# A change to a kernel

A Trainium2 kernel in raw Bass. Each change is traced through the code before it is run; then its result is given, and at the end why.

## The inputs

From the reference program:

~~~python
kernel_name = 'mk_flamingo_gated_d2_seqx_r8_c0b0f7'
~~~

The reference program's inputs, by name, type and shape:

~~~text
x: float32 [64, 64, 256]
ctx_512: float32 [64, 64, 64]
g_xattn: float32 [2]
g_ffn: float32 [2]
L0_ffn_gate_w: float32 [64, 256]
L0_ffn_gu_w: float32 [64, 128, 256]
L0_ffn_dp_w: float32 [64, 256, 64]
L0_ffn_sh_gate_w: float32 [64, 256]
L0_ffn_sh_up_w: float32 [64, 256]
L0_ffn_sh_down_w: float32 [256, 64]
L0_ffn_sh_gate1_w: float32 [1, 256]
L1_xattn_Wc: float32 [256, 256]
L1_xattn_bc: float32 [256]
L1_ffn_w_fc: float32 [1024, 256]
L1_ffn_w_proj: float32 [256, 1024]
~~~

## The kernel

This version passes the check below. Parts that the changes do not touch are left out, as marked.

~~~python
import numpy as np
import concourse.bass as bass
from concourse import mybir
ALU = mybir.AluOpType
ACT = mybir.ActivationFunctionType
AX = mybir.AxisListType
F32 = mybir.dt.float32
F16 = mybir.dt.float16
BF16 = mybir.dt.bfloat16
I32 = mybir.dt.int32
RMAX = bass.bass_isa.ReduceOp.max
P = 128
B, S, H = 64, 64, 256
# ... lines 14 to 21 left out
KT = H // P
FF = 1024
NF = FF // P
PW = KT * 2 * P + H
SMW = 4 * 64
EW = 3 * H
SW = KT * P + H
EX1 = E + 1
XW = 2 * H
NHALF = 2
HT = NT // NHALF
HTOK = HT * P
TILES = 192
GT = 4
NG = TILES // GT
# ... lines 37 to 52 left out
NKD = 8
# ... lines 54 to 96 left out
def tile_columns():
    at, out = 0, {}
    for name, width in (("tix", TILES), ("t128", TILES), ("thr", HT), ("ebase", 1)):
# ... lines 100 to 102 left out
def tile_table():
# ... lines 104 to 110 left out
    put("thr", np.arange(HT)[None, :] * P)
# ... lines 112 to 124 left out
def inside(t):
    return not known(t) or 0 <= t < NT
def past(t, n):
    return not known(t) or t >= n
def sweep(eng, step, last):
    for t in range(-3, 4):
        step(t, t % NKD)
    with eng.Fori(4, NT - 2 * NKD + 5, NKD) as t:
        for q in range(NKD):
            step(t + q, (4 + q) % NKD)
    for t in range(NT - 4, last + 1):
        step(t, t % NKD)
# ... lines 137 to 149 left out
def flamingo_block(nc, x_in, ctx, ctxT, gates, consts, wpairs, wsmall, wshdown, wc_in, bc_in, wfc_in, wproj_in, out):
    sb = lambda name, shape, dt=F32: nc.alloc_sbuf_tensor(name, shape, dt)
    sem = nc.alloc_semaphore
    cols, CW = const_columns()
    x = sb("x", [P, NT, H])
# ... lines 155 to 158 left out
    KDS = sb("KDS", [P, 2 * NKD, 2 * S])
    KD = [KDS[:, 2 * n:2 * n + 2, :] for n in range(NKD)]
    gate = sb("gate", [P, 4])
    tg = sb("tg", [P, 4])
# ... lines 163 to 197 left out
    ON = [carve([H]) for _ in range(2)]
    ont_at = used[0]
    stage = [(carve([2 * KT, 2, I]), carve([2, H])) for _ in range(2)]
    used[0] = ont_at
    ONT = [carve([KT, P]) for _ in range(2)]
    XD = [carve([H]) for _ in range(2)]
# ... lines 204 to 214 left out
    XN = [carve([H]) for _ in range(2)]
# ... lines 216 to 237 left out
    shared = carve([H])
    cnt, ntw, endc, offc = (carve([NHALF]) for _ in range(4))
    GTC, ntf, ntf128, padf, AT = carve([NHALF, HT]), carve([NHALF], F16), carve([NHALF], F16), carve([NHALF], F16), carve([NHALF, TILES], F16)
# ... lines 241 to 250 left out
    YS = [carve([GT, H]) for _ in range(2)]
# ... lines 252 to 257 left out
    ys = [nc.dram_tensor(f"ys{h}", (YROWS, H), F32, kind="Internal").ap() for h in range(NHALF)]
# ... lines 259 to 262 left out
    YO = [carve([2 * H]) for _ in range(2)]
# ... lines 264 to 268 left out
    WP = fr[:, 10240:10240 + NF * H]
# ... lines 270 to 273 left out
    SLOTS = [[last_kb] + [kept[:, n * 8 * H:(n + 1) * 8 * H] for n in range(2)],
             [last_kb] + [fr[:, 18432 + n * 8 * H:18432 + (n + 1) * 8 * H] for n in range(2)]]
# ... lines 276 to 278 left out
    WP8 = hb[:, 10240:10240 + NF * H].rearrange("p (f h) -> p f h", f=NF)
    H8 = [hb[:, 12288 + 4096 * n:12288 + 4096 * (n + 1)].rearrange("p (f t) -> p f t", f=NF) for n in range(2)]
    bank8 = nc.alloc_psum_tensor("bank", [P, 8 * 512], F32)
    bank = [bank8[:, n * 512:(n + 1) * 512] for n in range(8)]
# ... lines 283 to 317 left out
    names = ("t1_ready", "q_ready", "bias_in", "vd_set", "vd_ready", "k16_ready", "mx_ready", "mx_done", "t2_ready", "q2_ready",
             "sc_ready", "ex_ready", "pv_ready", "pvs_ready", "ot_ready", "rc_done", "on_ready",
             "ont_ready", "onts_ready", "y_ready", "x_done")
    later = ("bias_in", "ont_ready", "onts_ready", "y_ready")
# ... lines 322 to 328 left out
    def tile_x(t):
        return x[:, bass.ds(t, 1), :].rearrange("p a h -> p (a h)") if not known(t) else x[:, t, :]
# ... lines 331 to 346 left out
    def top_at(step, t):
        return len(TOP) * t + TOP.index(step) + 1
    def inner_at(step, t):
        return len(INNER_STEPS) * t + INNER_STEPS.index(step) + 1
    def place_at(step, t):
        return len(PLACE) * t + PLACE.index(step) + 1
    mnames = ("xd", "gu", "sl", "in", "ih", "ih2", "il", "dn", "ye", "ya", "ix", "key", "key8", "wt8", "wt", "cb", "w8")
    M = {n: sem("m_" + n) for n in mnames}
    NGG = NHALF * NG
    fnames = ("tp_ready", "xf_ready", "am_done", "amx", "ams", "abs_ready", "c_done", "sx_ready", "u_done", "x8_ready",
              "wam", "was", "wabs", "wc_done", "wu_done", "w8_ready", "hm_done",
              "hr", "fs", "h_ready", "r_ready", "hs_ready", "hc_done", "hu_done", "h8_ready", "y_ready", "y_done")
    F = {n: sem("f_" + n) for n in fnames}
    with nc.Block() as block:
        def kd_done(t, q, layer):
            nk = LAYERS[layer][0]
            each = 16 * nk // NKD
            before = 0 if layer == 0 else 16 * LAYERS[0][0] * NT // NKD
            return before + each * (t + NKD - q) if known(t) else t * each + (before + each * (NKD - q))
        FILLS = 16 * NHALF * (NPAIR - 1)
        IX_DONE = NHALF + NT + 1
        ADDS = 9
        def got_all(eng, tile):
            for i in range(NSENT):
                eng.wait_ge(got[i], sent_count(i, tile + 1))
        @block.sync
        def _(sp):
# ... lines 374 to 377 left out
            def own_rows(layer):
# ... lines 379 to 381 left out
                for n in range(nk // 2):
                    at = slice(n * rp + 2 * d, n * rp + 2 * d + 2)
                    sp.dma_start(KDS[at], consts[at, a:a + 2 * S].unsqueeze(1).to_broadcast([2, 2 * NKD, 2 * S])).then_inc(d_own, 16)
# ... lines 385 to 400 left out
            def pair(n, dst, done):
                sp.dma_start(dst[0].rearrange("p m e i -> p (m e i)"), wpairs[:, bass.ds(n, 1), 0:KT * 2 * P].rearrange("p a w -> p (a w)")).then_inc(done, 16)
                for half in range(2):
                    sp.dma_start(dst[1][half * I:(half + 1) * I], wpairs[:, bass.ds(n, 1), KT * 2 * P:PW].rearrange("(e i) a w -> i e (a w)", e=2)).then_inc(done, 16)
# ... lines 405 to 426 left out
            sp.wait_ge(A[0]["x_done"], NT)
# ... lines 428 to 435 left out
            for i in range(NSENT):
                sp.wait_ge(sent[i], sent_count(i, HT))
# ... lines 438 to 441 left out
            def rows(g):
                h, a = g // NG, g % NG * GT
                _, v = nc.values_load_multi_w_load_instructions(TAB[0:1, h, 1, a:a + GT], engines=[sp.engine], min_val=0, max_val=XROWS - P,
                                                                skip_runtime_bounds_check_because="the table's rows all lie inside")
                return v
            def fetch(g):
                v = rows(g)
                for q in range(GT):
                    if g >= 2 and q % 2 == 0:
                        sp.wait_ge(R_["tp"], NT + 2 * (g - 2) + q // 2 + 1)
                    sp.dma_start(RAW[g % 2][:, q, :], xs[g // NG][bass.ds(v[q], P), :]).then_inc(d_xr[g % 4], 16)
            def store(g):
                sp.wait_ge(M["ye"], g + 1)
                sp.wait_ge(M["ya"], g + 1)
                a = g % NG * GT * P
                sp.dma_start(ys[g // NG][a:a + GT * P, :].rearrange("(q p) h -> p q h", p=P), YS[g % 2]).then_inc(d_ys[g % 2], 16)
            for g in range(3):
                fetch(g)
            for g in range(NGG + 1):
                if g + 3 == NG:
                    for i in range(NSENT):
                        sp.wait_ge(sent[i], sent_count(i, NT))
                if g + 3 < NGG:
# ... lines 465 to 467 left out
                if g == NG:
# ... lines 469 to 472 left out
                if g == NGG - 1:
                    sp.wait_ge(M["cb"], ADDS * HT)
                    for part in range(2):
                        again(part)
            sp.wait_ge(M["dn"], NGG)
            sp.wait_ge(M["ye"], NGG)
            sp.wait_ge(M["ya"], NGG)
            for i in range(2):
                sp.wait_ge(d_ys[i], 16 * NGG // 2)
# ... lines 482 to 484 left out
            sp.dma_start(bc, bc_in.rearrange("(a d) -> a d", a=1).to_broadcast([P, H])).then_inc(d_late, 16)
            for t in range(2, NT // 4):
                keys(t, 1)
            with sp.Fori(0, NCH) as c:
                for i in range(2):
                    sp.wait_ge(F["y_done"], 2 * c + i + 1)
                    stand_alone(sp, side_s)
                    sp.dma_start(ov[:, bass.ds(c * TPC + 2 * i, 2), :], YO[i].rearrange("p (a h) -> p a h", h=H)).then_inc(stored[i], 16)
# ... lines 493 to 495 left out
        def _(pool):
# ... lines 497 to 500 left out
            def rstd(t, j, layer):
                n, l = STAT_BASE[layer] + t + 1, LNS[layer]
                pool.wait_ge(l["mv"], n)
                pool.tensor_tensor(ve[:, j, :], mv[:, j, 1:2], epsilon[:, :], ALU.add).then_inc(l["ve"], 1)
                pool.wait_ge(l["ve"], n)
                pool.tensor_tensor(rs[:, j, :], ve[:, j, :], neghalf[:, :], ALU.pow).then_inc(l["rs"], 1)
            def deviations(t, j):
# ... lines 508 to 515 left out
                pool.tensor_tensor(ve[:, at, :], mv[:, at, 1:2], epsilon[:, :].unsqueeze(1).to_broadcast([P, k, 1]), ALU.add).then_inc(ve2, 1)
                pool.wait_ge(ve2, n)
                pool.tensor_tensor(rs[:, at, :], ve[:, at, :], neghalf[:, :].unsqueeze(1).to_broadcast([P, k, 1]), ALU.pow).then_inc(rs2, 1)
            def attention(layer, a):
# ... lines 520 to 524 left out
                else:
                    pool.wait_ge(M["ye"], NGG)
                    pool.wait_ge(M["ya"], NGG)
# ... lines 528 to 536 left out
                def step(t, q):
                    j = q % 2
                    if layer == 0 and inside(t - 1):
                        pool.wait_ge(whi_done, 2 * t)
                        stand_alone(pool, side_v)
                        pool.tensor_tensor(gu_view(t - 1, SW), stage[1 - j][0].rearrange("p m e i -> p e m i"), gu_view(t - 1, 0), ALU.subtract).then_inc(wlo_done, 1)
                    if layer == 0 and inside(t + 3):
                        rstd(t + 3, 1 - j, 0)
                    if layer == 1 and (inside(t + 4) or inside(t - 3)):
                        deviations(t, j)
                    if layer == 1 and inside(t):
                        pool.wait_ge(LNA["out"], STAT_BASE[2] + t + 1)
                        pool.tensor_tensor(tile_x(t), tile_x(t), bcg, ALU.add).then_inc(a["bias_in"], 1)
                    if layer == 0 and inside(t + 1):
                        if known(t) and t in (-1, 2):
                            pool.wait_ge(d_ctx[t > 0], 32)
                        if past(t, 1):
                            pool.wait_ge(a["pv_ready"], t)
                            stand_alone(pool, side_v)
                        pool.tensor_tensor(VD[1 - j].rearrange("p b (n h w) -> p (b n) h w", h=2, w=P // nk)[:, :, :, 0:d],
                                           V[:, bass.ds((t + 1) * 2, 2), :].rearrange("p b (n h d) -> p (b n) h d", h=2, d=d),
                                           ones[:, 0:2].unsqueeze(1).unsqueeze(3).to_broadcast([P, 2 * npair, 2, d]), ALU.mult).then_inc(a["vd_ready"], 1)
                    if layer == 0 and inside(t - 1):
                        pool.wait_ge(wlo_done, 2 * t - 1)
                        stand_alone(pool, side_v)
                        pool.wait_ge(a["vd_ready"], min(t + 2, NT) if known(t) else t + 2)
                        stand_alone(pool, side_v)
                        pool.tensor_tensor(RW[I:P, bass.ds(2 * t - 2, 2), KT * P:SW], stage[1 - j][1][I:P],
                                           RW[I:P, bass.ds(2 * t - 2, 2), KT * P:SW], ALU.subtract).then_inc(wlo_done, 1)
                        pool.wait_ge(wlo_done, 2 * t)
                        stand_alone(pool, side_v)
                if layer == 0:
                    sweep(pool, step, LAST[layer])
                else:
# ... lines 571 to 584 stand in the diff
                    pool.wait_ge(got[n % NSENT], 16 * (n // NSENT))
                if k == 0 and t >= NSLOT:
                    pool.wait_ge(M["cb"], ADDS * (t - NSLOT + 1))
                pool.indirect_dma_start(SLOTS[t // HT][t % NSLOT][:, k * H:(k + 1) * H], None, ys[t // HT],
                                        bass.IndirectOffsetOnAxis(ap=idx[:, t, k:k + 1], axis=0)).then_inc(got[n % NSENT], 16)
            attention(0, A[0])
            pool.wait_ge(A[0]["x_done"], NT)
            for t in range(0, NT, LNB):
                n, l = STAT_BASE[1] + t + LNB, LNS[1]
                pool.wait_ge(l["mv"], n)
                pool.tensor_tensor(ver[:, t:t + LNB, :], mvr[:, t:t + LNB, 1:2], epsilon[:, :].unsqueeze(1).to_broadcast([P, LNB, 1]), ALU.add).then_inc(l["ve"], LNB)
                pool.wait_ge(l["ve"], n)
                pool.tensor_tensor(rsr[:, t:t + LNB, :], ver[:, t:t + LNB, :], neghalf[:, :].unsqueeze(1).to_broadcast([P, LNB, 1]), ALU.pow).then_inc(l["rs"], LNB)
            for t in range(NT):
                pool.wait_ge(R_["lo"], t + 1)
                pool.wait_ge(R_["place"], place_at("index", t))
                for n in range(t * 8, t * 8 + 8):
                    if n >= NSENT:
                        pool.wait_ge(sent[n % NSENT], 16 * (n // NSENT))
                    pool.indirect_dma_start(xs[t // HT], bass.IndirectOffsetOnAxis(ap=at_row[:, t, n % 8:n % 8 + 1], axis=0), ROW[t % NROW], None).then_inc(sent[n % NSENT], 16)
            for i in range(NSENT):
                pool.wait_ge(sent[i], sent_count(i, NT))
            pool.wait_ge(M["wt"], 1)
            pool.memset(KDS[:, :, :].rearrange("p b t -> p (b t)"), 0.0).then_inc(kd_zero, 1)
            pool.wait_ge(M["ix"], IX_DONE)
            for i in range(2):
                pool.wait_ge(d_ys[i], 16 * NG // 2)
            for n in range(8 * HT):
                gather(n)
            for i in range(2):
                pool.wait_ge(d_ys[i], 16 * NGG // 2)
# ... lines 616 to 618 left out
            def rounded_x(c, j):
# ... lines 620 to 623 left out
                pool.tensor_tensor(UX[j], UX[j], CX[j], ALU.add).then_inc(F["u_done"], 1)
# ... lines 625 to 631 left out
        def _(act):
# ... lines 633 to 639 left out
            act.activation(tg[:, :], gate[:, :], ACT.Tanh).then_inc(tanh_done, 1)
            def attention(layer, a):
# ... lines 642 to 650 left out
                def step(t, q):
                    j = q % 2
                    if inside(t):
                        for n in range(npair // 2):
                            exps(t, j, n)
                    if inside(t + 2):
                        act.wait_ge(a["t1_ready"], t + 3)
                        act.copy(Q1[j], bank[0].rearrange("p (g s) -> p g s", g=G)).then_inc(a["q_ready"], 1)
                    if inside(t):
                        for n in range(npair // 2, npair):
                            exps(t, j, n)
                    if inside(t - 1):
                        act.wait_ge(a["pv_ready"], t)
                        act.copy(PVS.rearrange("p g (b s) -> p g b s", b=2),
                                 bank[1].rearrange("p (b g s) -> p g b s", b=2, g=G)).then_inc(a["pvs_ready"], 1)
                    if inside(t + 1):
                        act.wait_ge(a["t2_ready"], t + 2)
                        act.copy(Q2[1 - j], bank[0].rearrange("p (g s) -> p g s", g=G)).then_inc(a["q2_ready"], 1)
                    if layer == 1 and inside(t - 2):
                        act.wait_ge(a["ont_ready"], t - 1)
                        act.copy(ONT[j], bank[6][:, 0:H].rearrange("p (k t) -> p k t", k=KT)).then_inc(a["onts_ready"], 1)
                    if layer == 0 and inside(t):
                        if known(t) and t < 2:
                            act.wait_ge(d_stage[t], 48)
                        else:
                            act.wait_ge(d_w, 48 * (t - 1))
                        act.copy(gu_view(t, 0), stage[j][0].rearrange("p m e i -> p e m i")).then_inc(whi_done, 1)
                        act.copy(RW[:, bass.ds(2 * t, 2), KT * P:SW], stage[j][1]).then_inc(whi_done, 1)
                    if layer == 1 and known(t) and t == 3:
                        act.wait_ge(d_ctx[1], 64)
                    if layer == 1 and inside(t + 1):
                        for half in range(2):
                            act.copy(value_blocks(layer, 1 - j, half), value_rows(layer, t + 1, half)).then_inc(a["vd_ready"], 1)
                    if layer == 1 and inside(t - 4):
                        act.wait_ge(F["tp_ready"], t - 3)
                        act.copy(XF[:, :, bass.ds((t - 4) * P, P)], bank[7][:, 0:H].rearrange("p (k t) -> p k t", k=KT)).then_inc(F["xf_ready"], 1)
                    if layer == 1 and known(t) and 0 <= t < 4:
                        weight_magnitudes(t)
                sweep(act, step, LAST[layer])
            attention(0, A[0])
            act.wait_ge(A[0]["x_done"], NT)
# ... lines 692 to 695 left out
            def high(t):
# ... lines 697 to 700 left out
                act.copy(ROW[t % NROW][:, 0:H], XN[t % 2]).then_inc(R_["hi"], 1)
# ... lines 702 to 740 left out
            for g in range(NGG + 1):
                j = g % 2
                if g + 1 < NGG:
                    turned_rows(g + 1)
                if g < NGG:
# ... lines 746 to 789 left out
        def _(dve):
            def stats(t, j, layer):
                n, l = STAT_BASE[layer] + t + 1, LNS[layer]
                dve.bn_stats(st[:, j, :], tile_x(t)).then_inc(l["stats"], 1)
# ... lines 794 to 801 left out
            def biggest(dst, src, done):
                dve.tensor_reduce(dst, src, AX.X, ALU.max, apply_absolute_value=True).then_inc(done, 1)
            def weight_scales(s):
# ... lines 805 to 807 left out
                elif s == 1:
# ... lines 809 to 816 left out
            def quantise(src, inv, cc, uu, n, kind):
# ... lines 818 to 820 left out
                dve.scalar_tensor_tensor(uu, src, inv, cc, ALU.mult, ALU.add).then_inc(F[kind + "u_done"], 1)
# ... lines 822 to 828 left out
            def attention(layer, a):
# ... lines 830 to 836 left out
                else:
                    dve.wait_ge(d_late, 16 * 2)
                    dve.tensor_scalar(bcg, bc, tg[:, 1:2], None, ALU.mult).then_inc(bcg_done, 1)
# ... lines 840 to 858 left out
                def query(t, j, q):
                    norm(t, j, ln, XG[q].rearrange("p g (n w) -> p g n w", n=npair)[:, :, :, 0:2 * d].rearrange("p g n (k d) -> p g n k d", d=d),
                         tile_x(t).rearrange("p (n k g d) -> p g n k d", n=npair, g=G, d=d))
# ... lines 862 to 869 left out
                def first_step(t, q):
# ... lines 871 to 873 left out
                        maxima(t + 1, (q + 1) % NXG, 1)
                    if inside(t - 2):
                        inverse(t - 2)
                    if inside(t + 2):
                        short_keys(t + 2, (q + 2) % NKD)
                    if inside(t + 3):
                        if known(t) and t == -3:
                            dve.wait_ge(d_x[0], 16)
                        if known(t) and t in (1, 3):
                            dve.wait_ge(d_x[(t + 1) // 2], 16)
                        dve.bn_stats(st[:, 1 - j, :], tile_x(t + 3)).then_inc(LNA["stats"], 1)
                    if inside(t - 2):
                        weighted(t - 2, j)
                    if inside(t + 3):
                        dve.wait_ge(LNA["stats"], t + 4)
                        stand_alone(dve, side_v)
                        dve.bn_aggr(mv[:, 1 - j, :], st[:, 1 - j, :]).then_inc(LNA["mv"], 1)
                    if inside(t + 1):
                        maxima(t + 1, (q + 1) % NXG, 2)
                        maxima(t + 1, (q + 1) % NXG, 3)
                    if inside(t - 2):
                        dve.wait_ge(a["on_ready"], t - 1)
                        dve.scalar_tensor_tensor(tile_x(t - 2), ON[j], tg[:, 0:1], tile_x(t - 2), ALU.mult, ALU.add).then_inc(a["x_done"], 1)
                    if inside(t + 3):
                        query(t + 3, 1 - j, (q + 3) % NXG)
                def second_step(t, q):
                    j = q % 2
                    if inside(t + 1):
                        maxima(t + 1, (q + 1) % NXG, 0)
                        maxima(t + 1, (q + 1) % NXG, 1)
# ... lines 904 to 909 stand in the diff
                        dve.wait_ge(rs2, t + 4)
                    if inside(t - 4):
                        if past(t, 6):
                            dve.wait_ge(F["tp_ready"], t - 5)
                        norm(t - 4, 2 + j, 3, XD[j], tile_x(t - 4))
                    if inside(t + 3):
                        query(t + 3, 1 - j, (q + 3) % NXG)
# ... lines 917 to 929 stand in the diff
                    if inside(t + 4):
                        if t + 4 >= HT:
                            dve.wait_ge(M["cb"], ADDS * (t + 5))
                        stats(t + 4, j, ln)
                if layer == 0:
                    sweep(dve, first_step, LAST[layer])
                else:
                    stats(0, 0, ln)
                    for t in range(-3, LAST[layer] + 1):
                        second_step(t, t % NKD)
                        if t < 0:
                            weight_scales((0, 1, 3)[t + 3])
                        elif t < 4:
                            weight_rounding(t)
            attention(0, A[0])
            dve.wait_ge(A[0]["x_done"], NT)
            dve.wait_ge(d_route, 16 * 5)
            dve.tensor_copy(small_h[:, :, 0:E], smf[:, :, 0:E]).then_inc(R_["small"], 1)
            dve.tensor_copy(small_h[:, :, E:E + 1], smf[:, :, E + 2 * I:E + 2 * I + 1]).then_inc(R_["small"], 1)
            dve.wait_ge(R_["small"], 2)
            dve.tensor_tensor(small_l[:, :, 0:E], smf[:, :, 0:E], small_h[:, :, 0:E], ALU.subtract).then_inc(R_["small"], 1)
            dve.tensor_tensor(small_l[:, :, E:E + 1], smf[:, :, E + 2 * I:E + 2 * I + 1], small_h[:, :, E:E + 1], ALU.subtract).then_inc(R_["small"], 1)
            dve.wait_ge(R_["split"], 2)
            dve.tensor_tensor(RW[:, E, SW:EW].rearrange("p (k w) -> p k w", k=KT), smf[:, :, E:E + 2 * I],
                              RW[:, E, 0:KT * P].rearrange("p (k w) -> p k w", k=KT), ALU.subtract).then_inc(R_["split"], 1)
            dve.tensor_tensor(RW[I:P, E, KT * P:SW], shared[I:P], RW[I:P, E, KT * P:SW], ALU.subtract).then_inc(R_["split"], 1)
            def normalise(t):
                if t >= 2:
                    dve.wait_ge(R_["lo"], t - 1)
                l = LNS[1]
                dve.wait_ge(l["rs"], STAT_BASE[1] + t + 1)
                dve.tensor_scalar(XN[t % 2], tile_x(t), mvr[:, t, 0:1], rsr[:, t, :], ALU.subtract, ALU.mult).then_inc(l["out"], 1)
            def low(t):
                dve.wait_ge(R_["hi"], t + 1)
                dve.tensor_tensor(ROW[t % NROW][:, H:2 * H], XN[t % 2], ROW[t % NROW][:, 0:H], ALU.subtract).then_inc(R_["lo"], 1)
            def shared_inner(t):
                dve.wait_ge(R_["sth"], t + 1)
                dve.scalar_tensor_tensor(SGU[0:I], STH[0:I], 1.0, bank[6][0:I, 0:P], ALU.add, ALU.mult).then_inc(R_["inner"], 1)
# ... lines 968 to 977 left out
            def shared_gain(t):
                j = t % 2
                dve.wait_ge(R_["ex"], 2 * t + 2)
                dve.tensor_scalar(sg[j], th[j], 0.25, 0.25, ALU.mult, ALU.add).then_inc(R_["inner"], 1)
            def shared_out(t):
# ... lines 983 to 985 left out
                dve.tensor_scalar(sg[j], sg[j], tg[:, 2:3], None, ALU.mult).then_inc(R_["xadd"], 1)
                dve.wait_ge(R_["xadd"], 2 * t + 1)
                dve.scalar_tensor_tensor(tile_x(t), bank[7][:, 0:H], sg[j], tile_x(t), ALU.mult, ALU.add).then_inc(R_["xadd"], 1)
            def top(t):
# ... lines 990 to 1009 left out
                before = rcv("base") if t % HT == 0 else SUM[j]
                dve.tensor_tensor(SUM[1 - j], before, MK[j], ALU.add).then_inc(R_["top"], 1)
            def places(t):
# ... lines 1013 to 1016 left out
                if t % HT == HT - 1:
                    dve.tensor_tensor(cnt[0:E, t // HT:t // HT + 1], bank[4 + j][0:E, E:E + 1], tcv("ebase")[0:E], ALU.subtract).then_inc(R_["cn"], 1)
                dve.scalar_tensor_tensor(P1[:, t, :], bank[4 + j][:, 0:E], 1.0, MK[j], ALU.add, ALU.mult).then_inc(R_["place"], 1)
# ... lines 1020 to 1022 left out
                dve.tensor_scalar(at_row[:, t, :], p8[j], -1.0, None, ALU.add).then_inc(R_["place"], 1)
            for t in range(NT):
                n, l = STAT_BASE[1] + t + 1, LNS[1]
                dve.bn_stats(st[:, t % 4, :], tile_x(t)).then_inc(l["stats"], 1)
# ... lines 1027 to 1046 left out
            dve.tensor_reduce(ntw[0:E], GTC[0:E], AX.X, ALU.add).then_inc(R_["table"], 1)
# ... lines 1048 to 1065 left out
            for h in range(NHALF):
                dve.scalar_tensor_tensor(RO[0:1, h, :], bank[7][0:1, h * TILES:(h + 1) * TILES], -1.0, tcv("t128")[0:1], ALU.mult, ALU.add).then_inc(R_["table"], 1)
# ... lines 1068 to 1070 left out
            dve.scalar_tensor_tensor(RO[0:1], est, float(RS), RO[0:1], ALU.mult, ALU.add).then_inc(R_["table"], 1)
            dve.wait_ge(R_["table"], 4 * NHALF + 10)
            dve.tensor_scalar(TAB[0:1, :, 1, :], RO[0:1], float(E * RS), None, ALU.min).then_inc(R_["table"], 1)
            def own_places(h):
                own = P1[:, h * HT:(h + 1) * HT, :]
                dve.scalar_tensor_tensor(own, OFF[:, h:h + 1, :].to_broadcast([P, HT, E]), float(P), own, ALU.mult, ALU.add).then_inc(M["ix"], 1)
# ... lines 1077 to 1079 left out
            def own_index():
                dve.wait_ge(M["ix"], NHALF + NT)
                dve.wait_ge(d_fill, FILLS)
                dve.tensor_scalar(idx[:, :, :], P8, -1.0, None, ALU.add).then_inc(M["ix"], 1)
            def keys_of(n):
# ... lines 1085 to 1090 left out
                dve.scalar_tensor_tensor(KA, u, 0.125, EB, ALU.mult, ALU.add).then_inc(M["key"], 1)
# ... lines 1092 to 1098 left out
                dve.scalar_tensor_tensor(KB, KB, 2.0 ** 17, EB, ALU.mult, ALU.add).then_inc(M["key"], 1)
# ... lines 1100 to 1108 left out
            def shares(n):
                step = 2 ** 23 + 2 ** 22
                if n == 0:
                    dve.wait_ge(M["key8"], NT // 2)
                    dve.tensor_scalar(flat(W8), flat(K8A), float(step), None, ALU.add).then_inc(M["wt8"], 1)
                    dve.wait_ge(M["wt8"], 1)
                    dve.tensor_scalar(flat(W8), flat(W8), float(step), None, ALU.subtract).then_inc(M["wt8"], 1)
                if n == 1:
                    dve.wait_ge(M["wt8"], 2)
                    for i, key in enumerate((K8A, K8B)):
                        dve.scalar_tensor_tensor(flat(key), flat(key), 0.25, flat(W8), ALU.subtract, ALU.subtract).then_inc(M["wt8"], 1)
                if n == 2:
                    dve.wait_ge(M["wt8"], 4)
                    dve.scalar_tensor_tensor(flat(K8A), flat(K8B), 2.0 ** -17, flat(K8A), ALU.mult, ALU.add).then_inc(M["wt8"], 1)
                    dve.wait_ge(M["wt8"], 5)
                    dve.tensor_reduce(SUW, K8A, AX.X, ALU.add).then_inc(M["wt8"], 1)
                if n == 3:
                    dve.wait_ge(M["wt8"], 6)
                    dve.reciprocal(SUW, SUW).then_inc(M["wt8"], 1)
                    dve.wait_ge(M["wt8"], 7)
                    dve.tensor_scalar(SUW, SUW, tg[:, 2:3], None, ALU.mult).then_inc(M["wt8"], 1)
                    dve.wait_ge(M["wt8"], 8)
                    dve.tensor_tensor(W8, K8A, SUW.unsqueeze(2).to_broadcast([P, NT, 8]), ALU.mult).then_inc(M["wt"], 1)
            def beside(g):
                if g < NHALF:
                    own_places(g)
                elif g < NHALF + 8:
                    for t in range(4 * (g - NHALF), 4 * (g - NHALF) + 4):
                        own_first8(t)
                elif g == NHALF + 8:
                    own_index()
                elif 12 <= g < 28:
                    keys_of(g - 12)
# ... lines 1142 to 1160 stand in the diff
                    dve.wait_ge(M["gu"], (g - 1) * GT)
                dve.tensor_copy(XTP[g % 2][:, 2:4], tpm[1]).then_inc(M["xd"], 1)
            turned_rows(0)
            for j in range(2):
                dve.memset(IL[j][I:P].rearrange("p q t -> p (q t)"), 0.0).then_inc(il_zero, 1)
            for g in range(NGG + 1):
                j = g % 2
                if g + 1 < NGG:
                    turned_rows(g + 1)
                if g < NGG:
                    dve.wait_ge(M["gu"], (g + 1) * GT)
                    dve.wait_ge(M["sl"], g + 1)
                    if g >= 2:
                        dve.wait_ge(M["ih"], g - 1)
                        dve.wait_ge(M["il"], g - 1)
                    dve.tensor_tensor(IN[j], gub[j][I:P, :], SL[j], ALU.mult).then_inc(M["in"], 1)
                if g >= 1:
                    i = g - 1
                    dve.wait_ge(M["dn"], i + 1)
                    if i >= 2:
                        dve.wait_ge(d_ys[i % 2], 16 * (i // 2))
                    dve.tensor_copy(YS[i % 2][:, 0:2, :], yb[i % 2][0]).then_inc(M["ye"], 1)
                if g < NGG:
                    dve.wait_ge(M["ih"], g + 1)
                    if g >= 2:
                        dve.wait_ge(M["dn"], g - 1)
# ... lines 1187 to 1195 stand in the diff
            dve.wait_ge(F["am_done"], NT)
            biggest(FS[:, 0:1], AM[:, :], F["am_done"])
            dve.wait_ge(F["amx"], 3)
            dve.tensor_scalar(FS[:, 8:9], FS[:, 3:4], 1.0 / FP8_MAX, 1e-6, ALU.mult, ALU.max).then_inc(F["ams"], 1)
            dve.wait_ge(F["ams"], 1)
            dve.reciprocal(FS[:, 11:12], FS[:, 8:9]).then_inc(F["ams"], 1)
            dve.wait_ge(F["ams"], 2)
            dve.tensor_scalar(FS[:, 17:18], FS[:, 11:12], GRID, None, ALU.mult).then_inc(F["ams"], 1)
            dve.tensor_tensor(FS[:, 16:17], FS[:, 8:9], FS[:, 9:10], ALU.mult).then_inc(F["ams"], 1)
            dve.wait_ge(F["ams"], 4)
            def round_x(c, j):
                both = lambda ap: ap.rearrange("p (k t) -> p k t", k=KT)
                if past(c, 2):
                    dve.wait_ge(F["x8_ready"], c - 1)
                if known(c) and c == 0:
                    quantise(XF[:, :, 0:CH], FS[:, 11:12], both(CX[j]), both(UX[j]), c, "")
                    dve.wait_ge(F["u_done"], 1)
                    dve.tensor_tensor(X8[:, :, 0:CH], both(UX[j]), both(CX[j]), ALU.subtract).then_inc(F["x8_ready"], 1)
                else:
                    dve.wait_ge(F["abs_ready"], c + 1)
                    dve.tensor_scalar(CX[j], CX[j], FLOOR, None, ALU.max).then_inc(F["c_done"], 1)
            def first_pass(c, j):
                if not known(c) or c + 1 < NCH:
                    round_x(c + 1, 1 - j)
                for half in range(2):
                    n = 2 * c + half
                    dve.wait_ge(F["h_ready"], n + 1)
                    dve.tensor_reduce(HM[:, bass.ds(n, 1)], bank8[:, half * FGRP * CH:(half + 1) * FGRP * CH], AX.X, ALU.max).then_inc(F["hm_done"], 1)
            round_x(0, 0)
            tiles(dve, NCH, first_pass, 2)
# ... lines 1226 to 1237 left out
            dve.tensor_scalar(FS[:, 23:24], FS[:, 15:16], tg[:, 3:4], None, ALU.mult).then_inc(F["ams"], 1)
            dve.wait_ge(F["ams"], 9)
            def rounding(c, j):
                for f in range(NF):
# ... lines 1242 to 1246 left out
                    if f == 0 and past(c, 2):
                        dve.wait_ge(F["y_ready"], (c - 1) * 2)
# ... lines 1249 to 1252 left out
            def finish(c, j):
                for i in range(2):
                    dve.wait_ge(F["y_ready"], 2 * c + i + 1)
                    if past(c, 1):
                        dve.wait_ge(stored[i], 16 * c)
                    dve.scalar_tensor_tensor(YO[i], bank[4 + 2 * j + i][:, :], FS[:, 23:24],
                                             x[:, bass.ds(c * TPC + 2 * i, 2), :].rearrange("p a h -> p (a h)"),
                                             ALU.mult, ALU.add).then_inc(F["y_done"], 1)
# ... lines 1261 to 1263 left out
        def _(pe):
            def attention(layer, a):
# ... lines 1266 to 1270 left out
                def maxima(t, j, gp):
# ... lines 1272 to 1275 left out
                    for g in range(2 * gpu):
                        for b in range(2):
                            for r in range(2):
                                rows = slice(r * 64, (r + 1) * 64)
                                last[r] = pe.matmul(bank[2 + r][b * S:(b + 1) * S, g * hk * S:(g + 1) * hk * S],
                                                    Q1[j][rows, gp * 2 * gpu + g, b * S:(b + 1) * S], K16[j][rows, b, 0:hk * S],
# ... lines 1282 to 1284 left out
                def scores(t, q):
# ... lines 1286 to 1288 left out
                    for b in range(2):
                        for n in range(npair):
                            rows = slice(n * rp, (n + 1) * rp)
                            mm = pe.matmul(bank[4 + n][:, b * 256:(b + 1) * 256], KD[q][rows, b, :], Q2[q % 2][rows, :, b * S:(b + 1) * S],
# ... lines 1293 to 1306 left out
                def step(t, q):
# ... lines 1308 to 1334 left out
                    if inside(t - 2) and layer == 1:
                        pe.wait_ge(a["on_ready"], t - 1)
                        if past(t, 3):
                            pe.wait_ge(a["x_done"], t - 2)
# ... lines 1339 to 1345 left out
                    if inside(t - 2) and layer == 1:
                        pe.wait_ge(a["onts_ready"], t - 1)
                        for k in range(KT):
                            mm = pe.matmul(bank[6][:, H:2 * H], ONT[j][:, k, :], wc[:, k, :], start=(k == 0), stop=(k == KT - 1))
                        mm.then_inc(a["y_ready"], 1)
# ... lines 1351 to 1361 left out
                sweep(pe, step, LAST[layer])
            attention(0, A[0])
            pe.wait_ge(A[0]["x_done"], NT)
# ... lines 1365 to 1372 left out
            def ranks(t):
# ... lines 1374 to 1378 left out
                mm = pe.matmul(bank[4 + j][:, 0:E], rcv("ones"), rcv("base") if t % HT == 0 else SUM[j], start=False, stop=True)
                if t % HT == HT - 1:
# ... lines 1381 to 1403 left out
            def shared_down(t):
# ... lines 1405 to 1409 left out
                pe.matmul(bank[7][:, 0:H], SIH, w0, start=True, stop=False)
                pe.matmul(bank[7][:, 0:H], SIL[0:I], w0[0:I], start=False, stop=True).then_inc(R_["sdn"], 1)
# ... lines 1412 to 1438 left out
            def experts(g):
                h, a = g // NG, g % NG * GT
                _, v = nc.values_load_multi_w_load_instructions(TAB[0:1, h, 0, a:a + GT], engines=[pe.engine], min_val=0, max_val=E - 1,
                                                                skip_runtime_bounds_check_because="the table holds 0 to E - 1 alone")
                return v
# ... lines 1444 to 1448 left out
                if g >= 1 and q == 2:
                    pe.wait_ge(M["xd"], g)
                for m in range(2 * KT):
                    mm = pe.transpose(tpm[q // 2][:, q % 2, m, :], RAW[g % 2][:, q, m * P:(m + 1) * P], rcv("ident"))
                if q % 2:
                    mm.then_inc(R_["tp"], 1)
            def gate_up(g, q, v):
                j = g % 2
                if q == 0:
                    if g >= 2:
                        pe.wait_ge(M["in"], g - 1)
                    pe.wait_ge(R_["xt"], NT + g + 1)
                if q == 2:
                    pe.wait_ge(M["xd"], g + 1)
                wx = RW[:, bass.ds(v[q], 1), :].rearrange("p a w -> p (a w)")
                split(gub[j][:, q * P:(q + 1) * P], lambda a, w, k: wx[:, w * SW + k * P:w * SW + (k + 1) * P],
                      lambda a, w, k: XTP[j][:, q, a * KT + k, :]).then_inc(M["gu"], 1)
            def down(g, v):
                j = g % 2
                if g == 0:
                    pe.wait_ge(il_zero, 2)
                pe.wait_ge(M["il"], g + 1)
                pe.wait_ge(M["ih2"], g + 1)
                for q in range(GT):
                    if g >= 2 and q == 0:
                        pe.wait_ge(M["ye"], g - 1)
                    if g >= 2 and q == 2:
                        pe.wait_ge(M["ya"], g - 1)
                    wx = RW[:, bass.ds(v[q], 1), KT * P:SW].rearrange("p a w -> p (a w)")
                    o = yb[j][q // 2][:, q % 2, :]
# ... lines 1479 to 1496 stand in the diff
            pe.wait_ge(F["w8_ready"], 4)
            def hidden(c, f, at):
                for k in range(KT):
                    mm = pe.matmul(bank[at][:, :], WF8[:, k, f * P:(f + 1) * P], X8[:, k, bass.ds(c * CH, CH)],
                                   start=(k == 0), stop=(k == KT - 1))
                return mm
            def first_pass(c, j):
                pe.wait_ge(F["x8_ready"], c + 1)
                for f in range(NF):
                    if f % FGRP == 0 and past(c, 1):
                        pe.wait_ge(F["hm_done"], 2 * c + f // FGRP - 1)
                    mm = hidden(c, f, f)
                    if f % FGRP == FGRP - 1:
                        mm.then_inc(F["h_ready"], 1)
            def product(j, i, f):
                return pe.matmul(bank[4 + 2 * j + i // 2][:, (i % 2) * H:(i % 2 + 1) * H], H8[j][:, f, i * P:(i + 1) * P], WP8[:, f, :],
                                 start=(f == 0), stop=(f == NF - 1))
            def project(c, j):
                pe.wait_ge(F["h8_ready"], (c + 1) * NF)
                if past(c, 2):
                    pe.wait_ge(F["y_done"], 2 * c - 2)
                for i in range(TPC):
                    for f in range(NF):
                        mm = product(j, i, f)
                    if i % 2:
                        mm.then_inc(F["y_ready"], 1)
            def second_pass(c, j):
                for f in range(NF):
                    if past(c, 1) or f >= 4:
                        pe.wait_ge(F["r_ready"], c * NF + f - 3)
# ... lines 1527 to 1538 left out
            for i in (1, 3):
                for f in range(NF):
                    mm = product(j, i, f)
                mm.then_inc(F["y_ready"], 1)
def kernel(**inputs):
# ... lines 1544 to 1550 left out
    dp = a["L0_ffn_dp_w"].reshape(NPAIR, 2, H, I).transpose(1, 3, 0, 2).reshape(P, NPAIR, H)
    small = np.concatenate([by_k(a["L0_ffn_gate_w"]), by_k(a["L0_ffn_sh_gate_w"]), by_k(a["L0_ffn_sh_up_w"]),
                            by_k(np.broadcast_to(a["L0_ffn_sh_gate1_w"], (E, H)))], axis=2)
    arrays = {
        "x": a["x"].reshape(B * S, H),
# ... lines 1556 to 1566 left out
        "wproj": a["L1_ffn_w_proj"].T.reshape(NF, P, H).transpose(1, 0, 2).reshape(P, NF * H),
# ... lines 1568 to 1574 left out
    out = nc.dram_tensor("out", (B * S, H), F32, kind="ExternalOutput").ap()
# ... lines 1576 to 1578 left out
    return r.results[0]["out"].reshape(B, S, H)
~~~

## The check

Each version is built for the chip and then run in the instruction-level simulator with its race detector on. The run must end, and the outputs must be finite and agree with the reference within bounds. A version can fail by a data race, a semaphore race, a deadlock, NaN or inf, wrong values, a read of memory that it has not written, or a refusal by the build. The simulator fills memory that was never written with NaN and refuses most reads of bytes that still belong to an earlier tile.

## Change 1, to the kernel above

~~~diff
--- before.py
+++ after.py
@@ -571,14 +571,16 @@
                     for t in range(-3, LAST[layer] + 1):
                         if t == -3:
                             deviations(t - 1, 0)
-                        for n in range(9 * (t + 3) // 2, min(9 * (t + 4) // 2, 8 * HT)):
+                        step(t, t % NKD)
+                        for n in range(asked(t), asked(t + 1)):
                             gather(8 * HT + n)
-                        step(t, t % NKD)
                         if t == -2:
                             pool.wait_ge(F["wam"], 2)
                             pool.partition_all_reduce(FS[:, 4:6], FS[:, 1:3], P, RMAX).then_inc(F["amx"], 1)
                         if t == NT - 1:
                             pool.partition_all_reduce(FS[:, 14:15], FS[:, 1:2], P, RMAX).then_inc(F["amx"], 1)
+            def asked(t):
+                return 22 * (t + 3) // 3 if t < 0 else min(22 + 106 * t // 25, 8 * HT)
             def gather(n):
                 t, k = n // 8, n % 8
                 if n >= NSENT:
@@ -904,6 +906,10 @@
                     if inside(t - 2):
                         inverse(t - 2)
                         weighted(t - 2, j)
+                    if inside(t - 3):
+                        dve.wait_ge(a["y_ready"], t - 2)
+                        dve.wait_ge(a["bias_in"], t - 2)
+                        dve.scalar_tensor_tensor(tile_x(t - 3), bank[6][:, H:2 * H], tg[:, 1:2], tile_x(t - 3), ALU.mult, ALU.add).then_inc(a["x_done"], 1)
                     if inside(t + 2):
                         short_keys(t + 2, (q + 2) % NKD)
                     if t + 4 >= 1 and (inside(t + 3) or inside(t - 4)):
@@ -917,13 +923,8 @@
                     if inside(t - 4):
                         dve.wait_ge(LND["out"], t - 3)
                         dve.tensor_reduce(AM[:, bass.ds(t - 4, 1)], XD[j], AX.X, ALU.max, apply_absolute_value=True).then_inc(F["am_done"], 1)
-                    if inside(t - 2):
-                        dve.wait_ge(a["y_ready"], t - 1)
-                        dve.wait_ge(a["bias_in"], t - 1)
-                        dve.scalar_tensor_tensor(tile_x(t - 2), bank[6][:, H:2 * H], tg[:, 1:2], tile_x(t - 2), ALU.mult, ALU.add).then_inc(a["x_done"], 1)
-                    for i in range(HT):
-                        if t == (8 * i + 7) * 2 // 9 - 1:
-                            combine(HT + i)
+                    for m in range(*(min(max((t + 2 + z) * 91 // 18, 0), ADDS * HT) for z in range(2))):
+                        combine(HT + m // ADDS, m % ADDS)
                     if inside(t - 3):
                         dve.wait_ge(a["x_done"], t - 2)
                         stats(t - 3, 3 - j, 3)
@@ -1142,19 +1143,21 @@
                     keys_first8(g - 12)
                 elif 28 <= g < 32:
                     shares(g - 28)
-            def combine(t):
+            def combine(t, n):
                 w = (W8 if t < HT else W8L)[:, t, :]
                 rows = SLOTS[t // HT][t % NSLOT].rearrange("p (k h) -> p k h", k=8)
                 done = ADDS * t
-                got_all(dve, t)
-                dve.tensor_scalar(rows[:, 0, :], rows[:, 0, :], w[:, 0:1], None, ALU.mult).then_inc(M["cb"], 1)
-                for k in range(1, 8):
-                    if k >= 2:
-                        dve.wait_ge(M["cb"], done + k - 1)
-                    acc = tile_x(t) if k % 2 else rows[:, 0, :]
-                    dve.scalar_tensor_tensor(acc, rows[:, k, :], w[:, k:k + 1], acc, ALU.mult, ALU.add).then_inc(M["cb"], 1)
-                dve.wait_ge(M["cb"], done + 8)
-                dve.tensor_tensor(tile_x(t), tile_x(t), rows[:, 0, :], ALU.add).then_inc(M["cb"], 1)
+                if n == 0:
+                    got_all(dve, t)
+                    dve.tensor_scalar(rows[:, 0, :], rows[:, 0, :], w[:, 0:1], None, ALU.mult).then_inc(M["cb"], 1)
+                elif n < 8:
+                    if n >= 2:
+                        dve.wait_ge(M["cb"], done + n - 1)
+                    acc = tile_x(t) if n % 2 else rows[:, 0, :]
+                    dve.scalar_tensor_tensor(acc, rows[:, n, :], w[:, n:n + 1], acc, ALU.mult, ALU.add).then_inc(M["cb"], 1)
+                else:
+                    dve.wait_ge(M["cb"], done + 8)
+                    dve.tensor_tensor(tile_x(t), tile_x(t), rows[:, 0, :], ALU.add).then_inc(M["cb"], 1)
             def turned_rows(g):
                 dve.wait_ge(R_["tp"], NT + 2 * g + 2)
                 if g >= 2:
@@ -1187,9 +1190,8 @@
                     dve.tensor_copy(IH[j][I:P], IH[j][0:I]).then_inc(M["ih2"], 1)
                     dve.tensor_tensor(IL[j][0:I], IN[j].rearrange("p (q t) -> p q t", q=GT), IH[j][0:I], ALU.subtract).then_inc(M["il"], 1)
                 beside(g)
-                for t in range(HT):
-                    if g == NG + 6 + 5 * t // 2:
-                        combine(t)
+                for m in range(*(min(max((g - NG - 6 + z) * 7 // 2, 0), ADDS * HT) for z in range(2))):
+                    combine(m // ADDS, m % ADDS)
             dve.wait_ge(M["dn"], NGG)
             dve.tensor_copy(W8L, W8).then_inc(M["w8"], 1)
             attention(1, A[1])
@@ -1479,18 +1481,20 @@
                     pe.matmul(o, IH[j][:, q, :], wx, start=True, stop=False)
                     mm = pe.matmul(o, IL[j][:, q, :], wx, start=False, stop=True)
                 mm.then_inc(M["dn"], 1)
-            held = [None, None]
+            held = [None, None, None]
+            held[0] = experts(0)
             for q in range(GT):
                 turn_rows(0, q)
             for g in range(NGG + 1):
                 if g < NGG:
-                    held[g % 2] = experts(g)
                     for q in range(GT):
-                        gate_up(g, q, held[g % 2])
+                        gate_up(g, q, held[g % 3])
                         if g + 1 < NGG:
                             turn_rows(g + 1, q)
+                if g + 1 < NGG:
+                    held[(g + 1) % 3] = experts(g + 1)
                 if g >= 1:
-                    down(g - 1, held[(g - 1) % 2])
+                    down(g - 1, held[(g - 1) % 3])
             pe.wait_ge(M["ye"], NGG)
             pe.wait_ge(M["ya"], NGG)
             attention(1, A[1])
~~~

### Trace

1. The diff, hunk by hunk.
 - Pool, layer 1 loop: `step(t, ...)` now runs before the gathers of that trip, and gather counts come from `asked`. This touches `got`, `SLOTS`, `idx` and `M["cb"]`.
 - DVE `second_step`: the `x_done` update moves from tile t-2 to tile t-3 and to an earlier place. It touches `bank[6][:, H:2*H]`, `tile_x`, `y_ready` and `bias_in`.
 - DVE: whole-tile `combine(HT + i)` becomes single additions `combine(HT + m // ADDS, m % ADDS)`.
 - `combine` takes a second argument n, and its nine operations become three branches.
 - DVE, expert loop: the first half's combine is also spread by m.
 - PE: `held` has three entries, and `experts(g + 1)` is loaded before `down(g - 1)`.

2. Sizes. B*S = 4096 tokens give NT = 32 tiles of P = 128, so HT = 16, 8*HT = 128 and ADDS*HT = 144. `SLOTS` lists three slots per half. NG = 48 and NGG = 96.

3. `combine` body. Is any wait lost in the split? n = 0 does `got_all` and the scaling. n = 1 adds row 1 into `tile_x(t)` without a wait, as before. For n = 2..7 the wait is `done + n - 1`, the same number as the old `done + k - 1`. n = 8 waits `done + 8`. Each call increments once, so a tile still adds 9. The operands are the old ones, so legality is unchanged.

4. First-half schedule. m runs from max((g-54)*7//2, 0) to the same at g+1. At g = 54 this is 0..3; at g = 95 it is 143 to min(147, 144), so all 144 are done. SP at g = 95 waits `M["cb"]` >= 144. DVE at g = 95 copies i = 94 and waits `d_ys[0]` >= 16*47, which the store of group 92 completes. `for g in range(3): fetch(g)` and the store calls run ahead of that; the exact store line is left out, but groups up to 92 precede it on any sensible reading. Pool's first-half gathers are followed by waits on `d_ys` and, in `attention(1, A[1])`, on `M["ye"]` and `M["ya"]`, but no first-half gather stands behind those waits. This closes as far as printed.

5. PE registers. `down(g-1)` uses `held[(g-1) % 3]`; the newly filled entry is (g+1) % 3, and `gate_up` used g % 3. These are three different residues. At the last trip g = 96 nothing is loaded and `down(95, held[2])` was filled at g = 94. Could `experts(0)` ahead of `turn_rows(0, q)` read `TAB` too early? The waits just before are among lines left out, so this stays open and carries no verdict.

6. The moved `x_done`. At DVE step t it waits `y_ready` >= t-2, the product of tile t-3, issued by PE at step t-1. PE at step t waits `on_ready` >= t-1 and then `x_done` >= t-2. DVE produces `weighted(t-2)` before the update, and its update needs only PE step t-1, so no circle forms. PE writes bank 6 for tile t-2 only after tile t-3 was read, so no bank collision appears. `stats(t-3)` follows with its own wait `x_done` >= t-2.

7. Second-half additions per DVE step: f(t) = (t+2)*91//18, clipped.
 - t = -3: range(0, 0), empty.
 - t = -2: range(0, 5).
 - t = -1: range(5, 10).
 - t = 1: range(15, 20).
 - t = 12: range(70, 75).
 - t = 26: range(141, 144), the last.

 Does `stats(t + 4)` get its tiles? At t = 12 it waits 9*17 = 153 while 144 + 75 = 219 have been issued. At t = 27 it waits 288 and 288 exist. That part is sound.

8. Second-half gathers per Pool step: asked(-3) = 0, asked(-2) = 22//3 = 7, asked(-1) = 44//3 = 14, asked(0) = 22, asked(1) = 22 + 4 = 26, and asked(25) = 128. So step -3 issues n = 0..6, and step -2 issues n = 7..13 only after `step(-2, ...)`.

9. The first addition, m = 0, falls in DVE step -2. `combine(16, 0)` calls `got_all(dve, 16)`, which waits for `sent_count(i, 17)` on every semaphore. That covers all eight gathers of tile 16, the last being `gather(128 + 7)`. Only seven were issued in Pool step -3. The eighth comes after `step(-2)`.

10. Does Pool's `step(-2)` need anything that DVE issues after that addition? It calls `deviations(-2, j)`, since `inside(t + 4)` is true for tile 2. The head of `deviations` is left out, but its tile can be fixed from printed lines. The extra call `deviations(t - 1, 0)` at t = -3 is `deviations(-4)`, matched by `stats(0, 0, ln)` before the DVE loop. DVE step t waits `rs2` >= t+4 before `query(t + 3)`; at t = -3 that is 1, the result of `deviations(-4)`, for tile 0. Hence `deviations(t)` serves tile t+4 and, for the other norm, tile t-3. It computes `ve` from `mv` of tile t+4, so it must follow that tile's `stats`.

11. `stats(t + 4, ...)` stands at the end of `second_step`, after the combine loop. For tile 2 that is DVE step -2, behind `got_all(dve, 16)`. The circle is:
 - DVE waits in step -2 for gather 135.
 - Pool has gather 135 behind `step(-2)`, whose `deviations(-2)` needs the statistics of tile 2.
 - The statistics of tile 2 stand behind the DVE's wait.

 Both engines handle their waits in queue order, since the Trainium skill's PSUM page gives the ScalarE, VectorE and GpSimdE queues as strict FIFO. Neither can pass its block.

12. Can another line break the circle? `got` is raised for the second half only by `gather(8 * HT + n)` in this loop. The first half's 128 gathers count for tiles 0 to 15. The order before the change avoided it twice over: gathers 4..8 ran before `step(-2)`, and `combine(HT)` ran at t = 14//9 - 1 = 0. A slot wait does not enter, as tile 16 needs only cb >= 9*14 = 126, already met by 144.

13. Next tile, for completeness. m = 9 falls in DVE step -1 and needs 16 gathers, while asked(-1) = 14, so the same circle would close again. m = 18 at t = 1 needs 24 and asked(1) = 26, so later tiles are served in time: m = 72 at t = 12 needs 72 and asked(12) = 22 + 50 = 72.

14. Weighing. The split body, the `x_done` move and the three-entry `held` hold up, apart from the unseen `TAB` wait. The circle at step -2 rests on counts of 7 against 8, and on one hidden wait that the data flow requires. It does not depend on timing. The expected first failure is a hang at the start of the second attention layer, with DVE in `got_all` for tile 16 and Pool in `deviations(-2)`.

Verdict before the run: it deadlocks (chance of passing: 5 in 100).

### Result

The version deadlocked.

~~~text
DeadlockException: Deadlock detected!
simulate(): machine quiescent with 19 timeline(s) still parked — deadlock:
  core 0 I-14116: parked on SemWait { wait: SyncWait { sync_type: semaphore, id: 110, ant_name: Some("got0"), wait_mode: sem_ge_imm, wait_value: Some(736), wait_reg: None }, receive_overhead_ns: 11 }
  core 0 I-35813: parked on SemWait { wait: SyncWait { sync_type: semaphore, id: 174, ant_name: Some("mx_done1"), wait_mode: sem_ge_imm, wait_value: Some(2), wait_reg: None }, receive_overhead_ns: 12 }
  core 0 I-3668: parked on SemWait { wait: SyncWait { sync_type: semaphore, id: 177, ant_name: Some("sc_ready1"), wait_mode: sem_ge_imm, wait_value: Some(8), wait_reg: None }, receive_overhead_ns: 0 }
  core 0 I-5995: parked on SemWait { wait: SyncWait { sync_type: semaphore, id: 141, ant_name: Some("ln_mv"), wait_mode: sem_ge_imm, wait_value: Some(67), wait_reg: None }, receive_overhead_ns: 35 }
  core 0 I-9066: parked on SemWait { wait: SyncWait { sync_type: semaphore, id: 175, ant_name: Some("t2_ready1"), wait_mode: sem_ge_imm, wait_value: Some(1), wait_reg: None }, receive_overhead_ns: 8 }
[cut]
~~~

## Trying a fix

Steps 8 to 12 found this circle. The DVE is parked on `got0` at 736, the count that gather 135 completes, and the Pool on `ln_mv` at 67, tile 2's statistics. Each trip's gathers must precede its `step`, which also serves later trips such as t = 8, 15 and 24.

~~~diff
--- before.py
+++ after.py
@@ -572,7 +572,7 @@
                         if t == -3:
                             deviations(t - 1, 0)
-                        step(t, t % NKD)
                         for n in range(asked(t), asked(t + 1)):
                             gather(8 * HT + n)
+                        step(t, t % NKD)
                         if t == -2:
                             pool.wait_ge(F["wam"], 2)
~~~

With gathers first, DVE step t may use asked(t + 1): 14 for the 8 needed at -2, 22 for 16 at -1, 60 for 56 at t = 8, 89 for 88 at 15, 128 for 128 at 24. Slot waits now precede `step`, but each is met by DVE step t - 1: gather 24 at t = 0 needs 9 additions of 10, gather 80 at t = 13 needs 72 of 75. The risk left is a hidden race, such as the unseen `TAB` wait. Chance of passing: 88 in 100.

The patched version passed the check.

The pass confirms that gathers issued ahead of `step` break the circle, and no second fault appeared; the patched version was not run on a chip. The patch cures the fault. It gives up only the change's `step`-first order, so slot waits stand before `step` again. "must precede its `step`" is too strong: larger counts in `asked` would also serve. Reading 67 as tile 2 guesses at a left-out base. The run showed no fault from the early `TAB` read.

## Why change 1 failed

The deciding rule comes from the code: all eight gathers of a tile must be issued before the Pool wait that depends on the rest of the DVE step in which that tile's combine starts. With `step(t)` first, only `asked(t)` gathers count; with the gathers first, `asked(t + 1)` do.

Before the change the gathers stood first and the combines began later. Tile 22, for one, began at t = 11, when 9 * 15 // 2 = 67 gathers had been asked against the 56 it needs.

A chip would hang as well: the circle is made of semaphore waits on in-order engine streams, and the hang page names unsatisfiable waits as a cause.

The trace in hindsight. The forecast was right, and steps 8 to 11 decided it. Step 10 rested on the left-out head of `deviations`, a doubt that the wait on `ln_mv`, read as tile 2, and the pass of the patched version largely remove.

Step 13 is false in "so later tiles are served in time". Tile 22 starts at step 8 (m = 54) and needs 56, but `asked(8)` = 22 + 33 = 55. Tiles 26 to 31 also fall short: 85 against 88 at step 15, 94 against 96 at step 17, 102 against 104 at step 19, 111 against 112 at step 21, 119 against 120 at step 23, and 123 against 128 at step 24. The patched version issues 60, 89, 98, 106, 115, 123 and 128 in time for these steps.

The `TAB` doubt of step 5 stands in lines that the patched version kept unchanged; its run reported no fault there.

To carry over. When a producer's and a consumer's work is spread over matching loop steps by two rounded formulas, and each engine also waits for the other, compare the counts at every step where a new tile begins, not only at the first and a middle one. Count only what the producer issues before its own wait in that step.
